# A change to a kernel

A Trainium2 kernel in raw Bass. Each change is traced through the code before it is run; then its result is given, and at the end why.

## The inputs

From the reference program:

~~~python
kernel_name = 'mk_decoder_preln_d2_seqx_r4_3b2358'
~~~

The reference program's inputs, by name, type and shape:

~~~text
x: float32 [16, 112, 512]
ctx_2048: float32 [16, 375, 512]
mask_BxSx4224_bf0: bool [16, 112, 1056]
L0_attn_weight_qkv: float32 [768, 512]
L0_attn_weight_proj: float32 [512, 512]
L0_xattn_ln_w: float32 [512]
L0_xattn_ln_b: float32 [512]
L0_xattn_wq: float32 [2048, 512]
L0_xattn_wq_scale: float32 []
L0_xattn_q_in_scale: float32 [512]
L0_xattn_wqx: float32 [2048, 512]
L0_xattn_wqx_scale: float32 []
L0_xattn_qx_in_scale: float32 [512]
L0_xattn_wk: float32 [1024, 512]
L0_xattn_wk_scale: float32 []
L0_xattn_k_in_scale: float32 [512]
L0_xattn_wv: float32 [1024, 512]
L0_xattn_wv_scale: float32 []
L0_xattn_v_in_scale: float32 [512]
L0_xattn_w_kv_x: float32 [2048, 512]
L0_xattn_qln_w: float32 [128]
L0_xattn_qln_b: float32 [128]
L0_xattn_kln_w: float32 [128]
L0_xattn_kln_b: float32 [128]
L0_xattn_qxln_w: float32 [128]
L0_xattn_qxln_b: float32 [128]
L0_xattn_kxln_w: float32 [128]
L0_xattn_kxln_b: float32 [128]
L0_xattn_wproj: float32 [512, 4096]
L0_xattn_proj_w_scale: float32 []
L0_xattn_proj_in_scale: float32 []
L0_xattn_proj_smooth: float32 [4096]
L0_ffn_gate_w: float32 [512, 8]
L0_ffn_w1: float32 [8, 512, 448]
L0_ffn_w2: float32 [8, 448, 512]
L0_ffn_w3: float32 [8, 512, 448]
L0_ffn_sw1: float32 [512, 448]
L0_ffn_sw2: float32 [448, 512]
L0_ffn_sw3: float32 [512, 448]
L0_ffn_expert_bias: float32 [8]
L1_attn_Wq: float32 [512, 512]
L1_attn_bq: float32 [512]
L1_attn_Wk: float32 [512, 512]
L1_attn_bk: float32 [512]
L1_attn_Wv: float32 [512, 512]
L1_attn_bv: float32 [512]
L1_attn_Wo: float32 [512, 512]
L1_attn_bo: float32 [512]
L1_xattn_wq: float32 [512, 512]
L1_xattn_wk: float32 [512, 512]
L1_xattn_wv: float32 [512, 512]
L1_xattn_wo: float32 [512, 512]
L1_ffn_W_up: float32 [2048, 512]
L1_ffn_W_gate: float32 [2048, 512]
L1_ffn_W_down: float32 [512, 2048]
~~~

## The kernel

This version passes the check below. Parts that the changes do not touch are left out, as marked.

~~~python
from contextlib import ExitStack
import concourse.bass as bass
from concourse import mybir
from concourse.alu_op_type import AluOpType as ALU
F32 = mybir.dt.float32
F32R = mybir.dt.float32r
BF16 = mybir.dt.bfloat16
U16 = mybir.dt.uint16
I32 = mybir.dt.int32
ACT = mybir.ActivationFunctionType
AX = mybir.AxisListType
P = 128
B = 16
S = 112
D = 512
DC = D // P
# ... lines 17 to 19 left out
def wait(eng, sem, value):
    if isinstance(value, int) and value <= 0:
        return
    eng.wait_ge(sem, value)
# ... lines 24 to 58 left out
    def sb(self, ctx, name, shape, dt):
        return ctx.enter_context(self.nc.sbuf_tensor(name, shape, dt))
# ... lines 61 to 90 left out
def grouped_attention(k, x, following, raw, zT, mask, yrow, ahead):
    nc, ps = k.nc, k.ps
    T, GROUP = S, 4
    wq, wk, wv, wo = following.parts()
    bias_cols, bias_o = following.bias_cols, following.bias_o
    scale = 32.0 ** -0.5
# ... lines 97 to 102 left out
    with ExitStack() as ctx:
        def sb(n, shape, dt=F32):
            return k.sb(ctx, f"a1_{n}", shape, dt)
# ... lines 106 to 134 left out
        def _(pe):
# ... lines 136 to 141 left out
            def project_unit(n):
                g, part, m = n // 8, (wq, wk)[n % 8 // 4], n % 4
# ... lines 144 to 188 left out
            def project_out(t):
                pe.wait_ge(s["out_low"], t + 2)
                pe.wait_ge(s["unit_taken"], min(2 * t + 11, 32))
                wait(pe, s["x_done"], t)
                for c in range(DC):
                    mm = product(pe, ps[6][0:T, :], [h[:, c, :] for h in oT], [h[:, c, :] for h in wo],
                                 c == 0, c == DC - 1)
                mm.then_inc(s["y_in_psum"], 1)
# ... lines 197 to 231 left out
        def _(act):
# ... lines 233 to 238 left out
            def take_unit(n):
# ... lines 240 to 242 left out
                act.activation(out[:, g % 2, m, :], ps[unit_bank(n)][:, 0:GROUP * T], ACT.Identity, scale=by,
                               bias=bias_cols[:, col:col + 1]).then_inc(s["unit_taken"], 1)
# ... lines 245 to 247 left out
            def exponential(t, r):
                act.wait_ge(s["minus_max"], 4 * t + r + 1)
                for c in range(4):
                    op = act.activation(prob[:, t % 2, r, c, :], prob[:, t % 2, r, c, :], ACT.Exp,
                                        bias=neg_max[:, r, c:c + 1], accum_out=total[:, r, c:c + 1])
# ... lines 253 to 256 left out
            def out_high(t):
                act.wait_ge(s["outT_in_psum"], t + 1)
                act.activation(oT[0][:], tiled(7), ACT.Copy).then_inc(s["out_high"], 1)
# ... lines 260 to 300 left out
        def _(dve):
            def normalise(b):
                wait(dve, s["zT_in_psum"], b - 1)
                if b >= READY:
                    dve.wait_ge(s["first_rooted"], 1 if b < 8 else 2 if b < LATE else 3)
                dve.tensor_scalar(z[:, b % 2], x[:, b, :], k.mean_var[0:T, b, 0:1], k.rstd[0:T, b:b + 1],
                                  ALU.subtract, ALU.mult).then_inc(s["z_ready"], 1)
# ... lines 308 to 328 left out
            def z_low(b):
                dve.wait_ge(s["z_high"], b + 1)
                high = zT[0][:, b // GROUP % 2, :, of_batch(b)]
                dve.tensor_tensor(zT[1][:, b // GROUP % 2, :, of_batch(b)], tiled(z_bank(b)), high.bitcast(F32),
                                  ALU.subtract).then_inc(s["z_low"], 1)
            def tops(t):
                dve.wait_ge(s["scores_in_psum"], t + 1)
                wait(dve, s["probsT_in_psum"], 4 * (t - 1))
                for r in range(4):
                    dve.tensor_tensor(prob[:, t % 2, r], tiled(r)[0:T], mask[:, None, :].to_broadcast([T, 4, T]),
                                      ALU.add).then_inc(s["scores_masked"], 1)
                    dve.wait_ge(s["scores_masked"], 4 * t + r + 1)
                    dve.tensor_reduce(neg_max[:, r], prob[:, t % 2, r], AX.X, ALU.max, negate=True)\
                        .then_inc(s["minus_max"], 1)
# ... lines 343 to 349 left out
            def add_out(t):
                dve.wait_ge(s["y_in_psum"], t + 2)
                dve.wait_ge(s["x_biased"], t + 1)
                dve.tensor_tensor(x[:, t, :], ps[6][0:T, :], x[:, t, :], ALU.add).then_inc(s["x_done"], 1)
# ... lines 354 to 402 left out
        def _(pool):
            def divide(t):
                for r in range(4):
                    pool.wait_ge(s["inverse_ready"], 2 * t + r // 2 + 1)
                    pool.tensor_tensor(prob[:, t % 2, r], prob[:, t % 2, r],
                                       inverse[:, r, :, None].to_broadcast([T, 4, T]), ALU.mult).then_inc(s["probs_ready"], 1)
# ... lines 409 to 445 left out
LN_W, LN_B = 22, 26
# ... lines 447 to 450 left out
HALF_HEADS = 8
FP8_MAX = 448.0
NT = S * B // P
# ... lines 454 to 467 left out
class HalfWeights:
    def __init__(self, k, raw, high, low, raw_scale, proj_scale):
        self.k, self.raw, self.high, self.low = k, raw, high, low
        self.raw_scale, self.proj_scale = raw_scale, proj_scale
# ... lines 472 to 475 left out
        self.scaled = [piece for piece in self.by_pool if self.scale_of(*piece) is not None]
    def on_dve(self, half, i):
        return i in QS or half < 2 or (half == 2 and i not in OS)
    def scale_of(self, half, i):
        if i in OS:
            return self.proj_scale[:]
# ... lines 482 to 484 left out
        return self.raw_scale[:, kind, i % DC:i % DC + 1]
# ... lines 486 to 488 left out
    def scale_raw(self, act, half, which):
        for i in which:
            raw = piece_of(*self.raw, i)
            act.wait_ge(self.k.weight_landed[i], 16 * (half + 1))
            act.activation(raw, raw, ACT.Copy, scale=self.scale_of(half, i)).then_inc(self.k.piece_scaled, 1)
    def round_high(self, act, half, which):
        for i in which:
            raw, out, scale = piece_of(*self.raw, i), piece_of(*self.high, i), self.scale_of(half, i)
            act.wait_ge(self.k.weight_landed[i], 16 * (half + 1))
            if (half, i) in self.scaled:
                act.wait_ge(self.k.piece_scaled, self.scaled.index((half, i)) + 1)
                scale = None
            act.activation(out, raw, ACT.Copy, scale=1.0 if scale is None else scale).then_inc(self.k.piece_high, 1)
# ... lines 502 to 506 left out
    def low_by_dve(self, dve, half, which):
        for i in which:
            scale = self.scale_of(half, i)
            dve.wait_ge(self.k.piece_high, self.every.index((half, i)) + 1)
            dve.scalar_tensor_tensor(out=piece_of(*self.low, i), in0=piece_of(*self.raw, i),
                                     scalar=1.0 if scale is None else scale, in1=piece_of(*self.high, i).bitcast(F32),
                                     op0=ALU.mult, op1=ALU.subtract).then_inc(self.k.piece_low_dve, 1)
    def wait_low(self, eng, half, which):
        piece = (half, max(which))
        if self.on_dve(*piece):
            eng.wait_ge(self.k.piece_low_dve, self.by_dve.index(piece) + 1)
        else:
# ... lines 519 to 525 stand in the diff
    w, wo = weights.high
    w_low, wo_low = weights.low
    xq_raw, ctx_raw = arriving
    wq, wk, wv = ([w[:, :, a:b], w_low[:, :, a:b]] for a, b in ((0, 1024), (1024, 1536), (1536, 2048)))
    wo_parts = [w_ for w_ in (wo[:], wo_low[:])]
    STEPS = 2 * B
    KT, KN = (1, S) if own else (3, KEYS // 3)
    NK = KT * KN
    H, GR = HALF_HEADS, HALF_HEADS // 2
# ... lines 535 to 538 left out
    U = 2 + 2 * KT
# ... lines 540 to 546 left out
    NV = 3 if own else 1
    NQ = min(NV, 2)
    names = ("xq_ready", "xv_ready", "ctx_high", "ctx_low", "unit_in_psum", "stat", "centre", "vareps",
             "rooted", "normed", "v_ready", "turned_in_psum", "turned_ready", "scores_in_psum", "minus_max", "exp_done",
# ... lines 551 to 553 left out
    with ExitStack() as ctx:
        def sb(n, shape, dt=F32):
            return k.sb(ctx, f"{name}_{n}", shape, dt)
        xq = sb("xq", [P, NV, DC, S], F32R)
# ... lines 558 to 575 left out
        scaled = sb("scaled", [P, H, S])
        clipped = probT_rows[:, 0].rearrange("p j a t -> p (j a t)").bitcast(BF16).rearrange("p (h t) -> p h t", t=S) \
            if own else sb("clipped", [P, H, S], BF16)[:]
        magic = sb("magic", [P, H, S], BF16)
# ... lines 580 to 614 left out
        def _(sp):
# ... lines 616 to 630 left out
            if own:
                weights.load(sp, pieces[0], OS)
                sp.wait_ge(k.x_stored, 16 * NT)
                sp.dma_start(x[:], x1.rearrange("b s d -> s b d")).then_inc(s["x_landed"], 16)
# ... lines 635 to 660 left out
        def _(pool):
            def root(b, n):
                rows = unit_rows(n)
                pool.wait_ge(s["centre"], 4 * (LU * b + n + 1))
                pool.tensor_tensor(ve[0:rows, n, :], mv[0:rows, n, :, 1], k.eps[0:rows, 0:4], ALU.add)\
                    .then_inc(s["vareps"], 1)
                pool.wait_ge(s["vareps"], LU * b + n + 1)
                pool.tensor_tensor(rstd[0:rows, n, :], ve[0:rows, n, :], k.half[0:rows, 0:4], ALU.pow)\
                    .then_inc(s["rooted"], 1)
# ... lines 670 to 674 left out
            def step(g, one_more, base=0):
                at = g % B if isinstance(g, int) else None
# ... lines 677 to 690 left out
        def _(pe):
# ... lines 692 to 725 left out
            def turn(b):
# ... lines 727 to 734 left out
                for n, groups in enumerate(KG):
                    for i, g in enumerate(groups):
                        for j in range(KT):
                            at = (i * KT + j) * KN
                            mm = pe.transpose(ps[TBANK[2 + n]][:, at:at + KN], kn[:, j, g, :], k.ident[0:KN, 0:KN])
                    mm.then_inc(s["turned_in_psum"], 1)
            def project_out(b):
                pe.wait_ge(s["cat_rounded"], b + 1)
                for h in range(H):
                    if isinstance(b, int) and b % B == 0 and h % 2 == 0:
                        weights.wait_low(pe, half_of(b), OS[h // 2:h // 2 + 1])
                    mm = product(pe, ps[Y_BANK][0:S, :], [catq[:, h, :]], [part[:, h, :] for part in wo_parts],
                                 h == 0, h == H - 1)
                mm.then_inc(s["y_in_psum"], 1)
# ... lines 749 to 758 left out
            def turn_probs(b, t):
# ... lines 760 to 765 left out
                for i in range(HS):
                    for j in range(KT):
                        at = (i * KT + j) * S
# ... lines 769 to 771 left out
            def weigh_values(b, pair):
# ... lines 773 to 779 left out
                at = (pair % 2) * 2 * S
# ... lines 781 to 830 left out
        def _(act):
# ... lines 832 to 856 left out
            def take_turned(b):
                for n in range(TG):
                    act.wait_ge(s["turned_in_psum"], TG * b + n + 1)
                    if n < 2:
                        out = qT[:, 4 * n:4 * n + 4, :].rearrange("p h t -> p (h t)")
                        at = ln_q
                    else:
                        out = kT[:, KG[n - 2][0]:KG[n - 2][-1] + 1, :].rearrange("p g t -> p (g t)")
                        at = ln_k
                    act.activation(out, ps[TBANK[n]][:, 0:out.shape[1]], ACT.Identity, scale=head_ln[:, at:at + 1],
                                   bias=head_ln[:, at + 1:at + 2]).then_inc(s["turned_ready"], 1)
            def exponential(b, t):
# ... lines 869 to 871 left out
                for i in range(HS):
                    h = HS * t + i
                    op = act.activation(prob[:, t % SLOTS, i, :], score_bank(t)[0:S, i * NK:(i + 1) * NK], ACT.Exp,
                                        bias=neg_max[:, h:h + 1], accum_out=total[:, h:h + 1])
# ... lines 876 to 885 left out
            def step(b, one_more, base=0):
                at = b % B if isinstance(b, int) else None
# ... lines 888 to 934 left out
        def _(dve):
# ... lines 936 to 939 left out
            def measure(b, n):
                rows = unit_rows(n)
                dve.wait_ge(s["unit_in_psum"], U * b + n + 1)
                for h in range(4):
                    dve.bn_stats(stats[0:rows, n, h, :], unit_bank(n)[0:rows, h * P:(h + 1) * P]).then_inc(s["stat"], 1)
# ... lines 945 to 950 left out
            def normalise(b, n):
                rows = unit_rows(n)
                if n == 0:
                    wait(dve, s["turned_in_psum"], TG * b)
                dve.wait_ge(s["rooted"], LU * b + n + 1)
                for h in range(4):
                    out = qn[:, 4 * n + h, :] if n < 2 else kn[:, n - 2, h, :]
                    op = dve.tensor_scalar(out, unit_bank(n)[0:rows, h * P:(h + 1) * P], mv[0:rows, n, h, 0:1],
                                           rstd[0:rows, n, h:h + 1], ALU.subtract, ALU.mult)
                op.then_inc(s["normed"], 1)
# ... lines 961 to 994 left out
            def add_out(b, base=0):
                dve.wait_ge(s["y_in_psum"], b + 1)
                if own and isinstance(b, int) and b == 0:
                    dve.wait_ge(s["x_landed"], 16)
                rows = x[:, bass.ds(sequence(b, base), 1), :].rearrange("p b d -> p (b d)")
                dve.tensor_tensor(rows, ps[Y_BANK][0:S, :], rows, ALU.add).then_inc(s["x_done"], 1)
            def step(b, one_more, base=0):
                first = isinstance(b, int) and b == 0
                at = b % B if isinstance(b, int) else None
# ... lines 1004 to 1093 left out
UP_COLS = DC * HID
# ... lines 1095 to 1108 left out
CHUNKS = {chunk(part, j): (part, j) for j in range(SETS) for part in "UGD"}
# ... lines 1110 to 1127 left out
class SecondWeights:
# ... lines 1129 to 1135 left out
    def parts(self):
        numbers = {c: n for n, c in FOLLOWING.items()}
        return [(self.high_of(numbers[c]), self.low_of(numbers[c])) for c in "qkvo"]
def expert_layer(k, x, io, wt, raw, yrow, following):
    nc, ps = k.nc, k.ps
    E = EXPERTS
# ... lines 1142 to 1164 left out
    def spent(eng, n):
        if n < 0:
            return
        part, j = CHUNKS[n]
# ... lines 1169 to 1171 left out
        def sb(n, shape, dt=F32):
            return k.sb(ctx, f"moe_{n}", shape, dt)
# ... lines 1174 to 1183 left out
        bias = sb("bias", [S, E])
# ... lines 1185 to 1195 left out
        before = sb("before", [S, S])
# ... lines 1197 to 1493 left out
            def measure(g):
                for b in range(4 * g, 4 * g + 4):
                    dve.bn_stats(stats[:, b, :], x[:, b, :]).then_inc(s["stat"], 1)
                for b in range(4 * g, 4 * g + 4):
                    dve.wait_ge(s["stat"], b + 1)
                    dve.bn_aggr(k.mean_var[0:S, b, :], stats[:, b, :]).then_inc(s["centre"], 1)
                dve.wait_ge(s["centre"], 4 * g + 4)
                dve.tensor_scalar(ve[:, 4 * g:4 * g + 4], k.mean_var[0:S, 4 * g:4 * g + 4, 1], EPS, None, ALU.add)\
                    .then_inc(s["vareps"], 1)
            def normalise(b):
                dve.wait_ge(s["rooted"], b // 4 + 1)
                if b >= 8:
                    dve.wait_ge(s["rzT_in_psum"], b - 7)
                    dve.wait_ge(z_stored[b % 8], 16)
                dve.tensor_scalar(side[:, b % 8, :], x[:, b, :], k.mean_var[0:S, b, 0:1], k.rstd[0:S, b:b + 1],
                                  ALU.subtract, ALU.mult).then_inc(s["z_ready"], 1)
            def z_low(b):
                dve.wait_ge(s["z_high"], b + 1)
                dve.tensor_tensor(by_group(b // 4, 1)[:, :, b % 4, :],
                                  ps[b % 4][:, 0:DC * S].rearrange("p (c t) -> p c t", t=S),
                                  by_group(b // 4, 0)[:, :, b % 4, :].bitcast(F32), ALU.subtract).then_inc(s["z_low"], 1)
# ... lines 1515 to 1539 left out
            def scale_rows(n):
                c, b = n % 2, n // 2
                if n < 8:
                    dve.wait_ge(z_stored[n % 8], 32)
                else:
                    dve.wait_ge(scattered[n % 8], 16 * (n // 8))
                dve.tensor_scalar(side[:, n % 8, :], x[:, b, :], k.mean_var[0:S, b, 0:1], scaled_by[:, c, b:b + 1],
                                  ALU.subtract, ALU.mult).then_inc(s["scaled"], 1)
# ... lines 1548 to 1680 left out
def wide_attention_layer(k, x, io, stream, magnitudes):
# ... lines 1682 to 1691 left out
    with ExitStack() as ctx:
        def sb(n, shape, dt=F32):
            return k.sb(ctx, f"wide_{n}", shape, dt)
        weights = [[sb(f"w{n}{i}", [P, DC, D], F32R) for i in range(2)] for n in "qkvo"]
        wq, wk, wv, wo = weights
# ... lines 1697 to 1724 left out
        def _(sp):
# ... lines 1726 to 1736 left out
            for m in range(MLP_SLOTS):
                at = (1 + m) * MLP_COLS
# ... lines 1739 to 1756 left out
        def _(pe):
# ... lines 1758 to 1778 left out
            def project_out(b):
                wait(pe, s["x_done"], b)
                pe.wait_ge(s["out_low"], b + 1)
                for c in range(DC):
                    mm = product(pe, ps[7][0:S, :], [h[:, c, :] for h in oT], [h[:, c, :] for h in wo],
                                 c == 0, c == DC - 1)
                mm.then_inc(s["y_in_psum"], 1)
# ... lines 1786 to 1849 left out
        def _(act):
# ... lines 1851 to 1864 left out
                act.activation(qT[0][:], tiled(4), ACT.Copy).then_inc(s["q_ready"], 1)
# ... lines 1866 to 1879 left out
            def out_high(b):
                act.wait_ge(s["outT_in_psum"], b + 1)
                act.activation(oT[0][:], tiled(6), ACT.Copy).then_inc(s["out_high"], 1)
# ... lines 1883 to 1925 left out
        def _(dve):
# ... lines 1927 to 1931 left out
            def normalise(b):
                wait(dve, s["zT_in_psum"], b)
                dve.tensor_scalar(z[:], x[:, b, :], k.mean_var[0:S, b, 0:1], k.rstd[0:S, bass.ts(b, 1)],
                                  ALU.subtract, ALU.mult).then_inc(s["z_ready"], 1)
            def z_low(b):
                dve.wait_ge(s["z_high"], b + 1)
                dve.tensor_tensor(zT[1][:], tiled(6), zT[0][:].bitcast(F32), ALU.subtract).then_inc(s["z_low"], 1)
# ... lines 1939 to 1963 left out
            def add_out(b):
                dve.wait_ge(s["y_in_psum"], b + 1)
                dve.tensor_tensor(x[:, b, :], ps[7][0:S, :], x[:, b, :], ALU.add).then_inc(s["x_done"], 1)
# ... lines 1967 to 2020 left out
MLP_COLS = 3 * D
MLP_SLOTS = 4
def ternary_mlp_layer(k, x, io, stream, magnitudes):
    nc, ps = k.nc, k.ps
    GB = 4
    G = B // GB
# ... lines 2027 to 2031 left out
    with ExitStack() as ctx:
# ... lines 2033 to 2050 left out
        def raw(m, n):
            at = (1 + m % MLP_SLOTS) * MLP_COLS + n * D
# ... lines 2053 to 2122 left out
        def _(dve):
            def normalise(g, j):
                b = GB * g + j
                wait(dve, s["zT_in_psum"], GB * (g - 1) + j + 1)
                dve.tensor_scalar(z[:, j, :], x[:, b, :], k.mean_var[0:S, b, 0:1], k.rstd[0:S, bass.ts(b, 1)],
                                  ALU.subtract, ALU.mult).then_inc(s["z_ready"], 1)
            def z_low(g):
                for j in range(GB):
                    dve.wait_ge(s["z_high"], GB * g + j + 1)
                    dve.tensor_tensor(zT[1][:, :, j, :], ps[j][:, 0:DC * S].rearrange("p (c t) -> p c t", t=S),
                                      zT[0][:, :, j, :].bitcast(F32), ALU.subtract).then_inc(s["z_low"], 1)
# ... lines 2134 to 2143 left out
            def step(g, one_more):
# ... lines 2145 to 2149 left out
                for m in range(MC):
# ... lines 2151 to 2155 left out
                    if one_more and MC - 6 <= m < MC - 6 + GB:
                        normalise(g + 1, m - MC + 6)
                    dve.wait_ge(s["gate_in_psum"], n + 1)
                    dve.wait_ge(s["silu_ready"], n + 1)
                    dve.scalar_tensor_tensor(out=h[:, m % 2, :], in0=ps[2 + m % 2][:, 0:N], scalar=neg_scale[:, 1:2],
                                             in1=silu[:, m % 2, :], op0=ALU.mult, op1=ALU.mult).then_inc(s["h_ready"], 1)
                low(MC - 1)
                if one_more:
                    z_low(g + 1)
                dve.wait_ge(s["y_in_psum"], MC * g + MC)
                for j in range(GB):
                    dve.scalar_tensor_tensor(out=x[:, GB * g + j, :], in0=ps[4 + j][0:S, :], scalar=neg_scale[0:S, 2:3],
                                             in1=x[:, GB * g + j, :], op0=ALU.mult, op1=ALU.add).then_inc(s["x_done"], 1)
            dve.tensor_reduce(one[:], magnitudes[:], AX.X, ALU.add).then_inc(s["sum_ready"], 1)
            for j in range(GB):
                normalise(0, j)
            dve.wait_ge(s["total_in_psum"], 1)
            dve.tensor_scalar(mean[:], ps[7][:, 0:3], 1.0 / (D * HIDDEN), 1e-8, ALU.mult, ALU.add)\
                .then_inc(s["mean_ready"], 1)
            dve.wait_ge(s["mean_ready"], 1)
            dve.tensor_scalar(neg_scale[:], mean[:], -1.0, None, ALU.mult).then_inc(s["scale_ready"], 1)
            dve.tensor_scalar(half[:, 0, :], mean[:], 0.5, None, ALU.mult).then_inc(s["scale_ready"], 1)
            dve.tensor_scalar(half[:, 1, :], mean[:], -0.5, None, ALU.mult).then_inc(s["scale_ready"], 1)
            dve.wait_ge(s["scale_ready"], 3)
            sign(0)
            z_low(0)
# ... lines 2182 to 2184 left out
        def _(sp):
            for m in range(MLP_SLOTS, MC):
                sp.wait_ge(s["sign"], 3 * (m - MLP_SLOTS) + 3)
                at = (1 + m % MLP_SLOTS) * MLP_COLS
                sp.dma_start(stream[:, at:at + MLP_COLS], io["L1f"][m]).then_inc(landed[m % MLP_SLOTS], 16)
# ... lines 2190 to 2193 left out
    k.next_stage()
NEAR = 2 * B
# ... lines 2196 to 2202 stand in the diff
    row_landed = [k.sem(f"open_row_landed{i}") for i in range(len(ROW_PARTS))]
    pieces = [(io["L0_qkv"], w, a) for a in range(0, 3072, 1024)] + [(io["L0_proj"], wo, a) for a in (0, 1024)]
# ... lines 2205 to 2207 left out
    with ExitStack() as ctx:
# ... lines 2209 to 2213 left out
        def _(sp):
            rows = io["x_by_position"].rearrange("(t p) d -> p t d", p=P)
            for i, (a, b) in enumerate(ROW_PARTS):
                sp.dma_start(xt[:, a:b, :], rows[:, a:b, :]).then_inc(row_landed[i], 16)
            for i, (src, dst, a) in enumerate(pieces):
                sp.dma_start(raw[:, i, :], src[:, a:a + 1024]).then_inc(landed[i], 16)
            sp.dma_start(cols[:], io["L0x_columns"]).then_inc(s["cols_landed"], 16)
        @block.gpsimd
        def _(pool):
            pool.memset(mask[:], 0.0).then_inc(s["made"], 1)
            pool.memset(zeros[:], 0.0).then_inc(s["made"], 1)
            pool.memset(ident16[:], 0.0).then_inc(s["made"], 1)
            pool.wait_ge(s["made"], 3)
            pool.affine_select(out=ident16[:], in_=ident16[:], compare_op=ALU.not_equal, fill=1.0, base=0,
# ... lines 2228 to 2244 left out
        def _(dve):
            dve.wait_ge(s["masked"], 3)
            for j in range(4):
                near = slice(NEAR * j, NEAR * j + NEAR)
                dve.tensor_copy(mask4[near].rearrange("p (c t) -> p c t", t=NEAR),
                                mask[near, None, near].to_broadcast([NEAR, 4, NEAR]))
            for i, (a, b) in enumerate(ROW_PARTS):
                dve.wait_ge(row_landed[i], 16)
                for t in range(a, b):
                    dve.bn_stats(stats[:, t, :], xt[:, t, :]).then_inc(s["stat"], 1)
# ... lines 2255 to 2264 left out
            dve.reciprocal(in_inverse[:], cols[:, IN_SCALE:IN_SCALE + 16]).then_inc(s["products"], 1)
            dve.tensor_tensor(raw_scale[:], cols[:, IN_SCALE:IN_SCALE + 16].rearrange("p (v c) -> p v c", c=DC),
                              cols[:, W_SCALE:W_SCALE + 4, None].to_broadcast([P, 4, DC]), ALU.mult)\
                .then_inc(s["products"], 1)
            dve.reciprocal(smooth_inverse[:], cols[:, SMOOTH:SMOOTH + 32]).then_inc(s["products"], 1)
# ... lines 2270 to 2291 stand in the diff
            return k.sb(ctx, f"a0_{n}", shape, dt)
        z, q, zT, prob, probT = in_place
# ... lines 2294 to 2300 left out
        stats = sb("stats", [T, 6])
        mv = sb("mv", [T, NT, 2])
# ... lines 2303 to 2309 stand in the diff
        shifted = sb("shifted", [P, 4, DC * T])
        near_scores = k.banks[:, 0:4, 0:4 * NEAR]
# ... lines 2312 to 2314 left out
        def part(w, c, cols):
            return [h[:, c, cols] for h in w]
# ... lines 2317 to 2323 left out
        def _(sp):
            def store_inputs(t):
                sp.wait_ge(s["rounded"], 4 * t + 4)
                sp.dma_start(io["xq_dram"][:, :, t, :], xq_cross[:, t % 2]).then_inc(k.xq_stored[t % 2], 16)
            sp.dma_start(k.zs_dram.rearrange("(t p) d -> p t d", p=P),
                         zeros[:, None, :].to_broadcast([P, SPARSE, D])).then_inc(s["cleared"], 16)
            for which in (QS, KS, VS):
                weights.load(sp, weight_pieces(io, 0), which)
            for t in range(NT):
                sp.wait_ge(s["x_done"], t + 1)
                sp.dma_start(x1[:, 8 * t:8 * t + 8, :].rearrange("b s d -> s b d"), xt[:, t, :]).then_inc(k.x_stored, 16)
                if t >= 2:
                    store_inputs(t - 2)
            store_inputs(NT - 2)
            store_inputs(NT - 1)
# ... lines 2339 to 2359 stand in the diff
                pe.wait_ge(s["z_ready"], t + 1)
                wait(pe, s["kv_taken"], t)
# ... lines 2362 to 2364 left out
            def project_qkv(t):
                pe.wait_ge(s["z_low"], t + 1)
                wait(pe, s["k_ready"], t)
                for bank, cols, sem in ((4, slice(0, D), "q_in_psum"), (5, slice(D, D + 2 * P), "kv_in_psum")):
                    for c in range(DC):
                        mm = product(pe, ps[bank][:, 0:cols.stop - cols.start], part(zT, c, slice(0, T)),
                                     part(wqkv, c, cols), c == 0, c == DC - 1)
# ... lines 2372 to 2378 stand in the diff
            def transpose_k(t):
                pe.wait_ge(s["kv_taken"], t + 1)
                pe.transpose(ps[4][:, 0:T], kv[:, t % 3, 0:P], k.ident[:]).then_inc(s["kT_in_psum"], 1)
            def scores(t):
                pe.wait_ge(s["q_ready"], t + 1)
                pe.wait_ge(s["k_ready"], t + 1)
                wait(pe, s["out_low"], t - 1)
                for r in range(4):
                    pe.matmul(ps[r][:, 0:4 * NEAR], ident16[:], mask4[:], start=True, stop=False)
# ... lines 2388 to 2392 left out
            def project_out(t):
                pe.wait_ge(s["out_low"], t + 1)
                wait(pe, s["x_done"], t)
                for c in range(DC):
                    mm = product(pe, ps[7], part(oT, c, slice(0, T)), part(wo, c, slice(0, D)), c == 0, c == DC - 1)
                mm.then_inc(s["y_in_psum"], 1)
            def weigh_values(t):
# ... lines 2400 to 2404 left out
                        mm = pe.matmul(ps[j][strip(r), 0:4 * NEAR], kv[strip(j), t % 3, P + 32 * r:P + 32 * r + 32],
                                       probT[strip(j), t % 2, r].rearrange("p c t -> p (c t)"), start=True, stop=True)
# ... lines 2407 to 2414 stand in the diff
            transpose_z(0)
            project_qkv(0)
            transpose_q(0)
# ... lines 2418 to 2436 stand in the diff
        def _(act):
            def z_high(t):
                act.wait_ge(s["zT_in_psum"], t + 1)
                act.activation(zT[0][:], tiled(5), ACT.Copy).then_inc(s["z_high"], 1)
            def take_q(t):
                act.wait_ge(s["q_in_psum"], t + 1)
                act.activation(q[:], ps[4], ACT.Copy, scale=32.0 ** -0.5).then_inc(s["q_taken"], 1)
# ... lines 2444 to 2447 left out
            def take_qT(t):
                act.wait_ge(s["qT_in_psum"], t + 1)
                act.activation(qT[:], tiled(6), ACT.Copy).then_inc(s["q_ready"], 1)
# ... lines 2451 to 2459 stand in the diff
                op.then_inc(s["exp_done"], 1)
# ... lines 2461 to 2474 stand in the diff
            take_qT(0)
# ... lines 2476 to 2497 stand in the diff
                wait(dve, s["zT_in_psum"], t)
                dve.tensor_scalar(z[:], xt[:, t, :], k.mean_var[:, t, 0:1], k.rstd[:, t:t + 1],
                                  ALU.subtract, ALU.mult).then_inc(s["z_ready"], 1)
# ... lines 2501 to 2510 stand in the diff
                dve.wait_ge(s["exp_done"], t + 1)
                dve.reciprocal(inverse[:], total[:]).then_inc(s["inverse_ready"], 1)
                dve.wait_ge(s["inverse_ready"], t + 1)
                dve.tensor_tensor(prob[:], prob[:], inverse[:, :, :, None].to_broadcast([T, 4, 4, NEAR]), ALU.mult)\
                    .then_inc(s["divided"], 1)
# ... lines 2516 to 2519 left out
            def out_low(t):
                dve.wait_ge(s["out_high"], t + 1)
                dve.tensor_tensor(in_strips(oT[1]), heads_of_strips(), in_strips(oT[0]).bitcast(F32), ALU.subtract)\
                    .then_inc(s["out_low"], 1)
            def add_out(t):
                dve.wait_ge(s["y_in_psum"], t + 1)
                dve.tensor_tensor(xt[:, t, :], ps[7], xt[:, t, :], ALU.add).then_inc(s["x_done"], 1)
            def measure(t):
                dve.wait_ge(s["x_done"], t + 1)
                dve.bn_stats(stats[:], xt[:, t, :]).then_inc(s["stat"], 1)
                dve.wait_ge(s["stat"], t + 1)
                dve.bn_aggr(mv[:, t, :], stats[:]).then_inc(s["centre"], 1)
                dve.wait_ge(s["centre"], t + 1)
                dve.tensor_scalar(ve[:, t:t + 1], mv[:, t, 1:2], 1.0 + EPS, EPS * EPS, ALU.mult, ALU.add)\
                    .then_inc(s["vareps"], 1)
            def normalise_twice(t):
                dve.wait_ge(s["rooted"], t + 1)
                if t == 0:
                    dve.wait_ge(s["cleared"], 16)
                wait(dve, s["z2T_in_psum"], t)
                dve.tensor_scalar(z2[:], xt[:, t, :], mv[:, t, 0:1], rstd[:, t:t + 1], ALU.subtract, ALU.mult)\
                    .then_inc(s["z2_ready"], 1)
# ... lines 2542 to 2548 stand in the diff
                dve.tensor_scalar(flat(magic[:]).bitcast(U16), yt.bitcast(U16), 0x7F80, 0x7F80,
                                  ALU.bitwise_and, ALU.bitwise_and).then_inc(s["exponent"], 1)
                dve.wait_ge(s["exponent"], t + 1)
                dve.tensor_scalar(flat(magic[:]), flat(magic[:]), 2.0 ** -6, 1.5 * 2.0 ** 20, ALU.max, ALU.mult)\
# ... lines 2553 to 2561 stand in the diff
                        wait(dve, k.xq_stored[t % 2], 16 * (t // 2))
                        out = xq_cross[:, t % 2].rearrange("p b (c s) -> p c b s", s=8)
                    dve.tensor_tensor(out,
                                      shifted[:, v].rearrange("p (c b s) -> p c b s", b=B, s=8),
                                      magic[:, v].rearrange("p (c b s) -> p c b s", b=B, s=8),
                                      ALU.subtract).then_inc(s["rounded"], 1)
# ... lines 2568 to 2595 stand in the diff
    return raw, k.sb(ctx, f"{name}_low", shape, F32R)
def decoder(nc, io):
    with ExitStack() as top:
        k = Core(nc, top)
        constants(k)
        x1 = nc.dram_tensor("x_after_L0_attention", (B, S, D), F32, kind="Internal").ap()
        xq_dram = nc.dram_tensor("L0_quantised_inputs", (P, B, NT, DC * 8), BF16, kind="Internal").ap()
        io["xq_dram"] = xq_dram
        k.zs_dram = nc.dram_tensor("expert_rows", (SPARSE * SLOT, D), F32, kind="Internal").ap()
# ... lines 2605 to 2612 stand in the diff
                a0_qkv = [k.sb(place, f"a0_qkv{i}", [P, DC, 768], F32R) for i in range(2)]
                z, q = (k.sb(place, f"a0_{n}", [P, D], F32) for n in ("z", "q"))
# ... lines 2615 to 2618 left out
            w = k.sb(cross, "w", [P, DC, 2048], F32R)
            wo = k.sb(cross, "wo", [P, HALF_HEADS, D], F32R)
            wo_raw, wo_low = raw_and_low(k, cross, "wo", [P, HALF_HEADS, D])
            weights = HalfWeights(k, (w_raw, wo_raw), (w, wo), (w_low, wo_low), products_of[0], products_of[4])
            with ExitStack() as place:
                cross_inputs = (k.sb(place, "cross_xq_raw", [P, DC * S], BF16), k.sb(place, "cross_ctx_raw", [P, DC, KEYS], F32))
            with ExitStack() as ctx:
                xq = k.sb(ctx, "xq_self", [P, 3, B, DC, S], BF16)
                with ExitStack() as first:
                    mask4 = k.sb(first, "a0_mask4", [P, 4 * NEAR], BF16)
                    ident16 = k.sb(first, "a0_ident16", [P, P], BF16)
                    zeros = k.sb(first, "a0_zeros", [P, D], F32)
                    with ExitStack() as stage:
                        mask = k.sb(stage, "a0_mask", [P, P], F32)
# ... lines 2633 to 2639 stand in the diff
                k.sb(ctx, "cross_xq_place", [P, DC * S], BF16)
                k.sb(ctx, "cross_ctx_place", [P, DC, KEYS], F32)
                normed_attention(k, "cross", x, x1, xq_dram, io, "cross", weights, cross_inputs, products_of)
# ... lines 2643 to 2711 left out
    io = {n: nc.dram_tensor(f"in_{n}", v.shape, _mybir.dt.from_np(v.dtype), kind="ExternalInput").ap()
          for n, v in lay.items()}
# ... lines 2714 to 2718 left out
~~~

## The check

Each version is built for the chip and then run in the instruction-level simulator with its race detector on. The run must end, and the outputs must be finite and agree with the reference within bounds. A version can fail by a data race, a semaphore race, a deadlock, NaN or inf, wrong values, a read of memory that it has not written, or a refusal by the build. The simulator fills memory that was never written with NaN and refuses most reads of bytes that still belong to an earlier tile.

## Change 1, to the kernel above

~~~diff
--- before.py
+++ after.py
@@ -519,7 +519,7 @@
             eng.wait_ge(self.k.piece_low_pool, self.by_pool.index(piece) + 1)
 def normed_attention(k, name, x, x1, inputs, io, phase, weights, arriving, products_of):
     nc, ps = k.nc, k.ps
-    raw_scale, in_inverse, ln_cols, smooth_inverse, proj_scale, head_ln = products_of
+    raw_scale, in_inverse, in_affine, smooth_inverse, proj_scale, head_ln = products_of
     own = phase == "self"
     ln_q, ln_k = (0, 2) if own else (4, 6)
     base_half = 0 if own else 2
@@ -2196,7 +2196,7 @@
 ROW_PARTS = [(0, 4), (4, 8), (8, 12), (12, 14)]
 def open_first_layer(k, io, place, xt, w, wo, mask, mask4, ident16, zeros, cols, products_of):
     nc = k.nc
-    raw_scale, in_inverse, ln_cols, smooth_inverse, proj_scale, head_ln = products_of
+    raw_scale, in_inverse, in_affine, smooth_inverse, proj_scale, head_ln = products_of
     names = ("cols_landed", "weight_high", "weight_low", "stat", "centre", "vareps", "rooted", "made", "masked",
              "products", "squared")
     s = {n: k.sem(f"open_{n}") for n in names}
@@ -2270,22 +2270,25 @@
             dve.tensor_tensor(proj_scale[:], cols[:, PROJ_SCALE:PROJ_SCALE + 1],
                               cols[:, PROJ_SCALE + 1:PROJ_SCALE + 2], ALU.mult).then_inc(s["products"], 1)
             dve.tensor_copy(head_ln[:], cols[:, HEAD_LN:HEAD_LN + 8]).then_inc(s["products"], 1)
-            dve.tensor_copy(ln_cols[:], cols[:, LN_W:LN_W + 2 * DC]).then_inc(s["products"], 1)
-            dve.wait_ge(s["products"], 6)
+            dve.wait_ge(s["products"], 1)
+            for part, at in zip(in_affine, (LN_W, LN_W + DC)):
+                dve.tensor_tensor(part[:], in_inverse[:].rearrange("p (v c) -> p v c", c=DC),
+                                  cols[:, None, at:at + DC].to_broadcast([P, 4, DC]), ALU.mult).then_inc(s["products"], 1)
+            dve.wait_ge(s["products"], 7)
             for n in (0, 4):
                 dve.tensor_scalar(head_ln[:, n:n + 2], head_ln[:, n:n + 2], P ** -0.5, None, ALU.mult)\
                     .then_inc(s["squared"], 1)
             dve.wait_ge(s["squared"], 2)
             dve.wait_ge(s["weight_low"], len(pieces))
     k.next_stage()
-def first_layer(k, io, weights, in_place, xt, x1, xq, wqkv, wo, mask4, ident16, in_inverse, ln_cols, zeros):
+def first_layer(k, io, weights, in_place, xt, x1, xq, wqkv, wo, mask4, ident16, in_affine, zeros):
     nc, ps = k.nc, k.ps
     T = P
     names = ("z_ready", "zT_in_psum", "z_high", "z_low", "q_in_psum", "kv_in_psum", "q_taken", "kv_taken",
              "qT_in_psum", "kT_in_psum", "q_ready", "k_ready", "scores_in_psum", "minus_max", "exp_done",
              "scores_turned", "inverse_ready", "divided", "probsT_ready", "outT_in_psum", "out_high",
              "out_low", "y_in_psum", "x_done", "cleared", "stat", "centre", "vareps", "rooted",
-             "z2_ready", "z2T_in_psum", "z2T_taken", "scaled", "clipped", "exponent", "magic", "shifted", "rounded")
+             "z2_ready", "z2T_in_psum", "scaled", "clipped", "exponent", "magic", "shifted", "rounded")
     s = {n: k.sem(f"a0_{n}") for n in names}
     with ExitStack() as ctx:
         def sb(n, shape, dt=F32):
@@ -2303,7 +2306,6 @@
         ve = sb("ve", [T, NT])
         rstd = sb("rstd", [T, NT])
         z2 = zeros
-        z2T = sb("z2T", [P, DC, T])
         y = sb("y", [P, 2, 4, DC * T], BF16)
         xq_cross = sb("xq_cross", [P, 2, B, DC * 8], BF16)
         magic = sb("magic", [P, 4, DC * T], BF16)
@@ -2339,21 +2341,11 @@
             sp.wait_ge(s["cleared"], 16)
         @block.gpsimd
         def _(pool):
-            def scale_rows(t):
-                pool.wait_ge(s["z2T_taken"], t + 1)
-                wait(pool, s["shifted"], t - 1)
-                pool.tensor_tensor(y[:, t % 2].rearrange("p v (c t) -> p v c t", c=DC),
-                                   z2T[:, None, :, :].to_broadcast([P, 4, DC, T]),
-                                   in_inverse[:].rearrange("p (v c) -> p v c", c=DC)[:, :, :, None]
-                                   .to_broadcast([P, 4, DC, T]), ALU.mult).then_inc(s["scaled"], 1)
             def root(t):
                 pool.wait_ge(s["vareps"], t + 1)
                 pool.tensor_tensor(rstd[:, t:t + 1], ve[:, t:t + 1], k.half[:, 0:1], ALU.pow).then_inc(s["rooted"], 1)
-            root(0)
-            for t in range(1, NT):
+            for t in range(NT):
                 root(t)
-                scale_rows(t - 1)
-            scale_rows(NT - 1)
         @block.tensor
         def _(pe):
             def transpose_z(t):
@@ -2372,7 +2364,7 @@
                     mm.then_inc(s[sem], 1)
             def transpose_q(t):
                 pe.wait_ge(s["q_taken"], t + 1)
-                wait(pe, s["z2T_taken"], t - 4)
+                wait(pe, s["scaled"], 4 * (t - 3))
                 for c in range(DC):
                     mm = pe.transpose(tiled(6)[:, c, :], q[:, c * P:(c + 1) * P], k.ident[:])
                 mm.then_inc(s["qT_in_psum"], 1)
@@ -2407,8 +2399,8 @@
                 mm.then_inc(s["outT_in_psum"], 1)
             def transpose_z2(t):
                 pe.wait_ge(s["z2_ready"], t + 1)
-                pe.wait_ge(s["q_ready"], min(t + 5, NT))
-                wait(pe, s["z2T_taken"], t)
+                pe.wait_ge(s["q_ready"], min(t + 4, NT))
+                wait(pe, s["scaled"], 4 * t)
                 for c in range(DC):
                     mm = pe.transpose(tiled(6)[:, c, :], z2[:, c * P:(c + 1) * P], k.ident[:])
                 mm.then_inc(s["z2T_in_psum"], 1)
@@ -2418,19 +2410,19 @@
             transpose_k(0)
             transpose_z(1)
             for t in range(NT + 3):
+                if t >= 3:
+                    transpose_z2(t - 3)
                 if t < NT:
                     scores(t)
-                if t + 1 < NT:
-                    project_qkv(t + 1)
-                if 2 <= t < NT + 2:
-                    project_out(t - 2)
                 if 1 <= t < NT + 1:
                     weigh_values(t - 1)
                 if t + 1 < NT:
+                    project_qkv(t + 1)
+                if 1 <= t < NT + 1:
+                    project_out(t - 1)
+                if t + 1 < NT:
                     transpose_q(t + 1)
                     transpose_k(t + 1)
-                if t >= 3:
-                    transpose_z2(t - 3)
                 if t + 2 < NT:
                     transpose_z(t + 2)
         @block.scalar
@@ -2451,9 +2443,9 @@
             def take_kT(t):
                 act.wait_ge(s["kT_in_psum"], t + 1)
                 act.activation(kT[:], ps[4][:, 0:T], ACT.Copy).then_inc(s["k_ready"], 1)
-            def exponentials(t):
+            def exponentials(t, strips):
                 act.wait_ge(s["minus_max"], t + 1)
-                for r in range(4):
+                for r in strips:
                     for c in range(4):
                         op = act.activation(prob[:, r, c, :], prob[:, r, c, :], ACT.Exp,
                                             bias=neg_max[:, r, c:c + 1], accum_out=total[:, r, c:c + 1])
@@ -2461,14 +2453,14 @@
             def out_high(t):
                 act.wait_ge(s["outT_in_psum"], t + 1)
                 act.activation(in_strips(oT[0]), heads_of_strips(), ACT.Copy).then_inc(s["out_high"], 1)
-            def take_z2T(t):
+            def scale_inputs(t, v):
                 act.wait_ge(s["z2T_in_psum"], t + 1)
-                wait(act, s["scaled"], t)
+                wait(act, s["shifted"], t - 1)
                 for c in range(DC):
-                    op = act.activation(z2T[:, c, :].rearrange("p (b i) -> p b i", b=B),
+                    op = act.activation(y[:, t % 2, v, c * T:(c + 1) * T].rearrange("p (b i) -> p b i", b=B),
                                         tiled(6)[:, c, :].rearrange("p (i b) -> p b i", b=B), ACT.Identity,
-                                        scale=ln_cols[:, c:c + 1], bias=ln_cols[:, DC + c:DC + c + 1])
-                op.then_inc(s["z2T_taken"], 1)
+                                        scale=in_affine[0][:, v, c:c + 1], bias=in_affine[1][:, v, c:c + 1])
+                op.then_inc(s["scaled"], 1)
             z_high(0)
             take_q(0)
             take_kv(0)
@@ -2476,22 +2468,29 @@
             take_kT(0)
             z_high(1)
             for t in range(NT + 3):
+                if t >= 3:
+                    scale_inputs(t - 3, 1)
+                    scale_inputs(t - 3, 2)
+                if 1 <= t < NT + 1:
+                    out_high(t - 1)
+                if t >= 3:
+                    scale_inputs(t - 3, 3)
                 if t < NT:
-                    exponentials(t)
+                    exponentials(t, (0, 1))
                 if t + 1 < NT:
                     take_q(t + 1)
                     take_kv(t + 1)
-                if 1 <= t < NT + 1:
-                    out_high(t - 1)
+                if t < NT:
+                    exponentials(t, (2, 3))
                 if t + 1 < NT:
                     take_qT(t + 1)
                     take_kT(t + 1)
-                if t >= 3:
-                    take_z2T(t - 3)
                 if t + 2 < NT:
                     z_high(t + 2)
                 if t >= NT:
                     weights.round_high(act, 0, (QS, KS, VS)[t - NT])
+                if 2 <= t < NT + 2:
+                    scale_inputs(t - 2, 0)
         @block.vector
         def _(dve):
             def normalise(t):
@@ -2501,10 +2500,11 @@
             def z_low(t):
                 dve.wait_ge(s["z_high"], t + 1)
                 dve.tensor_tensor(zT[1][:], tiled(5), zT[0][:].bitcast(F32), ALU.subtract).then_inc(s["z_low"], 1)
-            def tops(t):
+            def turn_scores(t):
                 dve.wait_ge(s["scores_in_psum"], t + 1)
                 wait(dve, s["probsT_ready"], t)
                 dve.transpose(prob[:].rearrange("p r c t -> p r (c t)"), near_scores).then_inc(s["scores_turned"], 1)
+            def tops(t):
                 dve.wait_ge(s["scores_turned"], t + 1)
                 dve.tensor_reduce(neg_max[:], prob[:], AX.X, ALU.max, negate=True).then_inc(s["minus_max"], 1)
             def turn_probs(t):
@@ -2542,7 +2542,7 @@
             def flat(a):
                 return a.rearrange("p v n -> p (v n)")
             def shift(t):
-                dve.wait_ge(s["scaled"], t + 1)
+                dve.wait_ge(s["scaled"], 4 * t + 4)
                 yt = flat(y[:, t % 2])
                 dve.tensor_scalar(yt, yt, FP8_MAX, -FP8_MAX, ALU.min, ALU.max).then_inc(s["clipped"], 1)
                 dve.wait_ge(s["clipped"], t + 1)
@@ -2553,9 +2553,9 @@
                     .then_inc(s["magic"], 1)
                 dve.wait_ge(s["magic"], t + 1)
                 dve.tensor_tensor(flat(shifted[:]), yt, flat(magic[:]), ALU.add).then_inc(s["shifted"], 1)
-            def round_back(t):
+            def round_back(t, parts):
                 dve.wait_ge(s["shifted"], t + 1)
-                for v in range(4):
+                for v in parts:
                     if v < 3:
                         out = xq[:, v].rearrange("p b c s -> p c b s")[:, :, :, 8 * t:8 * t + 8]
                     else:
@@ -2568,28 +2568,32 @@
             normalise(0)
             z_low(0)
             normalise(1)
-            z_low(1)
+            turn_scores(0)
             for t in range(NT + 4):
+                if t + 1 < NT:
+                    z_low(t + 1)
+                if 2 <= t < NT + 2:
+                    measure(t - 2)
+                if t + 2 < NT:
+                    normalise(t + 2)
                 if t < NT:
                     tops(t)
                 if t >= 4:
-                    shift(t - 4)
-                if 3 <= t < NT + 3:
-                    normalise_twice(t - 3)
-                if t + 2 < NT:
-                    normalise(t + 2)
-                if t < NT:
-                    turn_probs(t)
-                if 2 <= t < NT + 2:
-                    add_out(t - 2)
+                    round_back(t - 4, (2, 3))
                 if 1 <= t < NT + 1:
                     out_low(t - 1)
                 if 2 <= t < NT + 2:
-                    measure(t - 2)
-                if t >= 4:
-                    round_back(t - 4)
-                if t + 2 < NT:
-                    z_low(t + 2)
+                    normalise_twice(t - 2)
+                if 3 <= t < NT + 3:
+                    shift(t - 3)
+                if 1 <= t < NT + 1:
+                    add_out(t - 1)
+                if t < NT:
+                    turn_probs(t)
+                if 3 <= t < NT + 3:
+                    round_back(t - 3, (0, 1))
+                if t + 1 < NT:
+                    turn_scores(t + 1)
 def raw_and_low(k, ctx, name, shape):
     with ExitStack() as place:
         raw = k.sb(place, f"{name}_raw", shape, F32)
@@ -2605,8 +2609,9 @@
         rows = k.sb(top, "x", [P, B, D], F32)
         with ExitStack() as cross:
             products_of = [k.sb(cross, n, shape, F32) for n, shape in (
-                ("raw_scale", [P, 4, DC]), ("in_inverse", [P, 16]), ("ln_cols", [P, 8]), ("smooth_inverse", [P, 32]),
+                ("raw_scale", [P, 4, DC]), ("in_inverse", [P, 16]), ("smooth_inverse", [P, 32]),
                 ("proj_scale", [P, 1]), ("head_ln", [P, 8]))]
+            products_of.insert(2, [k.sb(cross, n, [P, 4, DC], F32) for n in ("in_factor", "in_offset")])
             x = rows[0:S]
             w_raw, w_low = raw_and_low(k, cross, "w", [P, DC, 2048])
             with ExitStack() as place:
@@ -2633,7 +2638,7 @@
                         cols = k.sb(stage, "cols", [P, COLUMNS], F32)
                         open_first_layer(k, io, w_raw, rows[:, 0:NT, :], a0_qkv, a0_o, mask, mask4, ident16, zeros, cols, products_of)
                     first_layer(k, io, weights, (z, q, zT, prob, probT), rows[:, 0:NT, :], x1, xq, a0_qkv, a0_o,
-                                mask4, ident16, products_of[1], products_of[2], zeros)
+                                mask4, ident16, products_of[2], zeros)
                 k.next_stage()
                 normed_attention(k, "self", x, x1, xq, io, "self", weights, cross_inputs, products_of)
             with ExitStack() as ctx:
~~~

### Trace

1. The diff, in order.
 - Both `products_of` unpackings: `ln_cols` becomes `in_affine`.
 - `open_first_layer`: the `ln_cols` copy goes; a wait on `products` 1 and two products into `in_affine` come; the final wait is 7.
 - `first_layer`: new signature; semaphore `z2T_taken` and buffer `z2T` go.
 - Pool: `scale_rows` goes, `root` stays.
 - PE: `transpose_q` and `transpose_z2` wait on `scaled` for bank 6; the loop is reordered.
 - ACT: `exponentials(t, strips)` is called twice per t; `scale_inputs(t, v)` writes `y`; reordered.
 - DVE: `turn_scores` is split from `tops`, `round_back` takes parts, `shift` waits `4 * t + 4`; reordered.
 - `decoder`: `in_factor` and `in_offset`, [P, 4, DC] F32, inserted at index 2; the call passes `products_of[2]`.

2. Does the `products` count still fit? The printed and hunk lines give `in_inverse` 1, `raw_scale` 2, `smooth_inverse` 3, `proj_scale` 4, `head_ln` 5, formerly `ln_cols` 6. Two products make 7, as the wait asks. The wait for 1 covers `in_inverse`, the first increment, and all increments come from DVE. The columns are `LN_W` = 22 and `LN_W + DC` = 26 = `LN_B`. The insert at 2 gives the unpack order raw_scale, in_inverse, in_affine, smooth_inverse, proj_scale, head_ln. `products_of[0]` and, for HalfWeights, `products_of[4]` remain raw_scale and proj_scale. Sizes: 32 floats replace 8 per partition, while `z2T` frees 2 KiB.

3. Bank 6 alternates between qT and z2T. At PE trip t, `transpose_z2(t - 3)` waits `q_ready` >= min(t + 1, NT). At t = 3 that is 4, so `take_qT(3)`, the last q in the bank, has read it. `scaled` >= 4 * (t - 3) covers all four reads of the previous z2T. `transpose_q(4)` in the same trip waits `scaled` 4 * (4 - 3) = 4, which is the four `scale_inputs(0, v)`. At t = NT + 2 the min holds `q_ready` at NT. Bank 6 is guarded.

4. Order of `scaled`. ACT ends trip t with `scale_inputs(t - 2, 0)` and does v = 1, 2, 3 for that tile in trip t + 1. The sequence is v = 0..3 of tile 0, then of tile 1, so `4 * t + 4` means whole tiles. Ranges: v = 0 for t = 2..NT + 1, the others for t = 3..NT + 2, both giving tiles 0..NT - 1. Reuse of `y[t % 2]`: writing tile 2 waits `shifted` >= 1, after `shift(0)`, its last reader. ACT supports scale and bias as [P, 1] columns, and PSUM input to an SBUF output is legal.

5. Could the new orders lock? Trip t = 3: ACT's first `scale_inputs(0, 1)` needs `transpose_z2(0)`, which needs `normalise_twice(0)` (DVE trip 2) and `take_qT(3)` (ACT trip 2, ahead of `scale_inputs(0, 0)`). `turn_scores(3)` ends DVE trip 2 and needs `scores(3)`, after that transpose on PE. `out_low(2)` needs `out_high(2)`, which needs `weigh_values(2)`; `project_out(2)` needs `out_low(2)`; `add_out(2)` follows on DVE. `shift(0)` needs `scaled` 4, issued by ACT before `exponentials(3)`, which needs only `tops(3)`, earlier on DVE. No printed cycle appears. Some waits in `weigh_values` are left out and are not judged.

6. Now `exponentials`. The loop is `for r in strips:` at body level, and the unchanged line after it is `op.then_inc(s["exp_done"], 1)`, at the same indentation as that loop. So each call increments once. The old code called it once per t: `exp_done` was t + 1 after tile t. The new code calls `exponentials(t, (0, 1))` and `exponentials(t, (2, 3))`: two increments per t. After tile 0 it is 2, after tile 1 it is 4.

7. Who waits on it? `turn_probs(t)` begins, on an unchanged line just past the hunk, `dve.wait_ge(s["exp_done"], t + 1)`. The question is whether anything else makes it wait for the second half.
 - t = 0: the wait for 1 is met when strips 0 and 1 finish. DVE then issues `dve.reciprocal(inverse[:], total[:])` over all four strips and `prob[:] * inverse`. ACT meanwhile does `take_q(1)`, `take_kv(1)`, then writes `prob[:, 2..3]` and `total[:, 2..3]`.
 - t = 1: the wait for 2 is already met by tile 0's second call, so DVE may divide before either half of tile 1.
 - t = 5: the wait for 6 is met by tile 2's second half.
 - t = NT - 1 = 13: the wait for 14 is met by tile 6.
 From t = 1 the wait orders nothing of the current tile.

8. Does another wait close it? On DVE between `tops(t)` and `turn_probs(t)` come `out_low(t - 1)`, `normalise_twice(t - 2)`, `shift(t - 3)` and `add_out(t - 1)`. `shift` waits on `scaled` up to `scale_inputs(t - 3, 3)`, which ACT issues before `exponentials(t, (0, 1))`. `out_low` waits on `out_high(t - 1)`, also earlier. `add_out(t - 1)` waits on `project_out(t - 1)`, which needs `out_low`, nothing later on ACT. In trip 0 none of these run. `inverse_ready` is DVE's own. Nothing orders the read of `total` and the read and write of `prob` against ACT's exponentials of strips 2 and 3. The Trainium skill's overview states that engines run in parallel and synchronise only through semaphores, so queue order on either side supplies no link.

9. How it appears. DVE reads and rewrites `prob[:]` while ACT reads and rewrites strips 2 and 3 of it: conflicting unordered accesses. On tile 0, `total` for strips 2 and 3 may also be read before its first write, so stale or NaN bytes are a secondary appearance of the same fault; wrong softmax values would follow too.

10. Remaining places. `round_back` in parts: `shift(t - 3)` overwrites `shifted` only behind its own wait on `magic`, whose increment DVE issues after `round_back(t - 4, (2, 3))` and so covers its reads, and `rounded` still counts 0, 1, 2, 3 per tile for `store_inputs`. `z2` rewriting waits `z2T_in_psum` t. These hold.

11. Weighing: the doubled `exp_done` against the unchanged `t + 1` is present on every tile and no other line orders the accesses. The forecast is a data race on `prob` and `total` between ACT and DVE; an unwritten read of `total` or a NaN is the less likely first report.

Verdict before the run: it fails with a data race (chance of passing: 4 in 100).

### Result

The version read memory that it had not written, or went out of bounds.

~~~text
RuntimeError: Attempt to read data for sbuf tensor a0_total (id: 49) accessed memory that's partially uninitialized
~~~

## Trying a fix

Step 7 found it: `a0_total` is the `total` that `dve.reciprocal` reads whole after the half-tile count 1 on tile 0. The id 49 only names the tensor. One increment after strip 3 mends this and keeps any left-out `t + 1` wait valid.

~~~diff
--- before.py
+++ after.py
@@ -2450,5 +2450,6 @@
                         op = act.activation(prob[:, r, c, :], prob[:, r, c, :], ACT.Exp,
                                             bias=neg_max[:, r, c:c + 1], accum_out=total[:, r, c:c + 1])
-                op.then_inc(s["exp_done"], 1)
+                if 3 in strips:
+                    op.then_inc(s["exp_done"], 1)
             def out_high(t):
                 act.wait_ge(s["outT_in_psum"], t + 1)
~~~

`exp_done` again reaches `t + 1` only after strips 2 and 3 of tile t, so `turn_probs(t)` finds all of `prob` and `total` written. The later increment could lock only if the second half needed `turn_probs(t)`; it follows `take_kv(t + 1)`, which needs `project_qkv(t + 1)` and hence `z_low(t + 1)`, earlier on DVE. The left-out waits in `weigh_values` and the rest of the reordering remain the risk. Chance of passing: 90 in 100.

The patched version passed the check.

The run confirms that one increment per tile, after strip 3, is enough for the check; the patched version was not run on a chip. The patch cures the fault and adds no more order than `turn_probs(t)` needs, and the split of `exponentials` stays. It gives up only the separate signal for strips 0 and 1. Raising the wait in `turn_probs` to count both calls is another place to mend. No hunk was tested alone.

## Why change 1 failed

A wait on a count orders only what the increments up to that count cover, so `t + 1` stands for a whole tile only while each tile adds one. The rule comes from the code's own counts. Before the change, one call per tile added its increment after all four strips, and that protected the division. A chip could be harmed too (not run): DVE could use stale sums, and could divide `prob` strips that ACT has not yet exponentiated.

The trace in hindsight. Steps 6 to 8 reached the real cause. Step 9 and step 11 misranked how it would show: step 11 calls the unwritten read of `total` "the less likely first report". It was assumed, although step 7 had already set out the events of trip 0, that an overlap of accesses would be reported before the read itself.

The printed loops point to the read coming first. In trip 0 DVE issues only `z_low(1)`, `normalise(2)` and `tops(0)` before `turn_probs(0)`, whereas ACT still has `take_q(1)` and `take_kv(1)` ahead of `exponentials(0, (2, 3))`. Step 9 itself said "may also be read before its first write", which on that order is the expected event.

Step 8's list of calls leaves out `round_back(t - 4, (2, 3))`; its printed waits, on `shifted` and `k.xq_stored`, do not order DVE after ACT's exponentials of tile t either. The patched version differs from the failing one only in the guard on the increment that step 6 counted.

To carry over. When a helper that ends in one increment is split into several calls per trip, recount every wait on that semaphore; then check in the first trip whether the early reader touches bytes never yet written, since that read can be reported before any race.
